# Two-layer Flamingo-style attention network with ternary-weight feed-forward blocks

A Trainium2 kernel in Tile, and a series of changes to it. Each change is traced through the code, then its result is given.

For four batches of 512 rows, the kernel runs a top-k adjacency layer and a Hadamard-rotated ternary feed-forward layer, then a sixteen-head attention layer and a second ternary feed-forward layer. Python generators interleave the work: while `alone[0]` is true batch 0's first layer shares the engines with weight loading, and afterwards `attention(first)` runs in front while `before(b)` and `last_weights()` are stepped behind it. TensorE does matmuls and transposes into three PSUM pools, VectorE does most of the elementwise work and the top-k rounds, ScalarE evacuates and applies table functions, and GpSimd, Sync and ScalarE issue the DMAs. Rotated keys and folded output weights go to DRAM tiles and are loaded again per head pair. The framework orders conflicting reads and writes of a tile by semaphores, except that two TensorE instructions get queue order only, and a tile waits at its first write until a slot of its tag is free.

## The inputs

The reference program's inputs, by name, type and shape:

~~~text
x: float32 [4, 512, 512]
ctx_512: float32 [4, 512, 128]
g_xattn: float32 [2]
g_ffn: float32 [2]
L0_xattn_Wq: float32 [128, 128]
L0_xattn_Wk: float32 [128, 128]
L0_xattn_gamma_raw: float32 []
L0_ffn_w_gate: float32 [2048, 512]
L0_ffn_w_up: float32 [2048, 512]
L0_ffn_w_down: float32 [512, 2048]
L1_xattn_Wq: float32 [2048, 512]
L1_xattn_w_kc_q: float32 [16, 128, 384]
L1_xattn_w_kc_kv: float32 [16, 128, 128]
L1_xattn_W_qr: float32 [16, 384, 64]
L1_xattn_W_kr: float32 [16, 128, 64]
L1_xattn_Wo: float32 [512, 2048]
L1_ffn_w_norm: float32 [512]
L1_ffn_w_gv: float32 [4096, 512]
L1_ffn_w_out: float32 [512, 2048]
~~~

## The kernel

This version passes the check below.

~~~python
import math
from contextlib import ExitStack
import concourse.bass as bass
import concourse.tile as tile
from concourse import mybir
from concourse.masks import make_identity
from concourse._compat import with_exitstack
F32 = mybir.dt.float32
BF = mybir.dt.bfloat16
AF = mybir.ActivationFunctionType
ALU = mybir.AluOpType
AX = mybir.AxisListType
P = 128
B, S, D = 4, 512, 512
NT = S // P
NC = D // P
FF = 2048
NF = FF // P
DC = 128
NH = 16
DQ = 384
TOPK = max(1, int(S * 0.3))
SIM_SCALE = 1.0 / (math.sqrt(32.0) * 4.0)
EPS = 1e-5
MAGIC = 12582912.0
GONE = -3.0e38
F8 = mybir.dt.float8e4
@with_exitstack
def flamingo_kernel(
    ctx: ExitStack,
    tc: tile.TileContext,
    x, cx, cxT, g_x, g_f, gamma_raw,
    wq0T, wk0T, gateT, upT, downT,
    wqh, wkcq, wkckv, wqr, wkr, woT,
    w_norm, gvT, outT,
    had, cosq, sinq, cosk, sink,
    out,
):
    nc = tc.nc
    const = ctx.enter_context(tc.tile_pool(name="const", bufs=1))
    small = ctx.enter_context(tc.tile_pool(name="small", bufs=4))
    xp = ctx.enter_context(tc.tile_pool(name="xp", bufs=8))
    dram = ctx.enter_context(tc.tile_pool(name="dram", bufs=1, space=bass.MemoryType.DRAM))
    bp = ctx.enter_context(tc.tile_pool(name="bg", bufs=1))
    hp = ctx.enter_context(tc.tile_pool(name="heads", bufs=2))
    wp = ctx.enter_context(tc.tile_pool(name="attn", bufs=2))
    ps = ctx.enter_context(tc.tile_pool(name="ps", bufs=4, space=bass.MemoryType.PSUM))
    pst = ctx.enter_context(tc.tile_pool(name="pst", bufs=2, space=bass.MemoryType.PSUM))
    psb = ctx.enter_context(tc.tile_pool(name="psb", bufs=2, space=bass.MemoryType.PSUM))
    def mm_ps(name):
        return ps.tile([P, 512], F32, tag="mm", name=name)
    def tr_ps(name):
        return pst.tile([P, 4, P], F32, tag="tr", name=name)
    alone = [True]
    turn_of = {"tr": 0, "big": 0, "front": 0}
    def mine(kind, every):
        turn_of[kind] += 1
        return not alone[0] or turn_of[kind] % every == 0
    def bg_ps(name):
        return psb.tile([P, 512], F32, tag="bg", name=name)
    def gate_ps(name):
        return mm_ps(name) if alone[0] else bg_ps(name)
    def bg_tr(name, dt=F32):
        if mine("tr", 4):
            return psb.tile([P, 4, P], dt, tag="bg", name=name)
        return pst.tile([P, 4, P], dt, tag="tr", name=name)
    def two_k(tag, bufs, name):
        return bp.tile([P, 512], F32, tag=tag, name=name, bufs=bufs)
    def front_t(name):
        if mine("front", 2):
            return two_k("front", 3, name)
        return wp.tile([P, 512], F32, tag="pp", name=name, bufs=7)
    def gate_t(name):
        if alone[0]:
            return wp.tile([P, 512], F32, tag="ro", name=name, bufs=7)
        return two_k("gate", 2, name)
    def back_t(name):
        return two_k("back", 2, name)
    def big(name):
        turn_of["big"] += 1
        if not alone[0] or turn_of["big"] % 5 in (1, 3, 0):
            return bp.tile([P, FF], F32, tag="big", name=name, bufs=3)
        t = wp.tile([P, NT, S], F32, tag="pT", name=name)
        return t.rearrange("p j s -> p (j s)")
    ident = const.tile([P, P], F32, tag="ident", name="ident")
    make_identity(nc, ident)
    identb = const.tile([P, P], BF, tag="identb", name="identb")
    nc.vector.tensor_copy(identb, ident)
    ones = const.tile([P, P], F32, tag="ones", name="ones")
    nc.vector.memset(ones, 1.0)
    magic = const.tile([P, 2], F32, tag="magic", name="magic")
    nc.vector.memset(magic[:, 0:1], MAGIC)
    nc.vector.memset(magic[:, 1:2], -MAGIC)
    had_sb = const.tile([P, P], F32, tag="had", name="had_sb")
    nc.scalar.dma_start(had_sb, had)
    wqk = const.tile([P, 2, DC], F32, tag="wqk", name="wqk")
    nc.scalar.dma_start(wqk[:, 0, :], wq0T)
    nc.scalar.dma_start(wqk[:, 1, :], wk0T)
    cos_q = const.tile([P, 3, S], F32, tag="cosq", name="cos_q")
    sin_q = const.tile([P, 3, S], F32, tag="sinq", name="sin_q")
    gx_raw = const.tile([P, 5], F32, tag="graw", name="gx_raw")
    nc.scalar.dma_start(gx_raw[:, 0:2], g_x.partition_broadcast(P))
    nc.scalar.dma_start(gx_raw[:, 2:4], g_f.partition_broadcast(P))
    nc.scalar.dma_start(gx_raw[:, 4:5], gamma_raw.partition_broadcast(P))
    gt = const.tile([P, 4], F32, tag="gt", name="gt")
    nc.scalar.activation(gt, gx_raw[:, 0:4], AF.Tanh)
    tgx0, tgx1, tgf0, tgf1 = (gt[:, i : i + 1] for i in range(4))
    gam = const.tile([P, 1], F32, tag="gam", name="gam")
    nc.scalar.activation(gam, gx_raw[:, 4:5], AF.Sigmoid)
    c_keep = const.tile([P, 1], F32, tag="ck", name="c_keep")
    nc.vector.tensor_scalar(c_keep, gam, -1.0, 1.0, ALU.mult, ALU.add)
    nc.vector.tensor_tensor(c_keep, c_keep, tgx0, ALU.mult)
    c_new = const.tile([P, 1], F32, tag="cn", name="c_new")
    nc.vector.tensor_scalar(c_new, gam, 0.5, tgx0, ALU.mult, ALU.mult)
    def drain(gen):
        try:
            while True:
                next(gen)
        except StopIteration as e:
            return e.value
    def rsqrt_cols(v, n, name):
        w = small.tile([P, n], F32, tag="rs_w", name=f"w_{name}")
        r = small.tile([P, n], F32, tag="rs_r", name=f"r_{name}")
        t = small.tile([P, n], F32, tag="rs_t", name=f"t_{name}")
        nc.vector.tensor_scalar(w, v, EPS, None, ALU.add)
        nc.scalar.activation(t, w, AF.Sqrt)
        nc.vector.reciprocal(r, t)
        nc.vector.tensor_tensor(t, r, r, ALU.mult)
        nc.vector.tensor_tensor(t, t, w, ALU.mult)
        nc.vector.tensor_scalar(t, t, -0.5, 1.5, ALU.mult, ALU.add)
        nc.vector.tensor_tensor(r, r, t, ALU.mult)
        return r
    def ln_stats(tiles, name):
        k = len(tiles)
        st = small.tile([P, k, 6], F32, tag=f"ln_st{k}", name=f"st_{name}")
        mv = small.tile([P, k, 2], F32, tag=f"ln_mv{k}", name=f"mv_{name}")
        for j, t in enumerate(tiles):
            nc.vector.bn_stats(st[:, j, :], t)
            nc.vector.bn_aggr(mv[:, j, :], st[:, j, :])
        return mv, rsqrt_cols(mv[:, :, 1], k, name)
    def ln_tile(dst, src, j, mv, r):
        nc.vector.tensor_scalar(
            dst, src, mv[:, j, 0:1], r[:, j : j + 1], ALU.subtract, ALU.mult
        )
    def scales(amax, mul, name):
        m = small.tile([P, 1], F32, tag="as_m", name=f"m_{name}")
        nc.vector.tensor_scalar(m, amax, mul, EPS, ALU.mult, ALU.max)
        sc = small.tile([P, 1], F32, tag="as_s", name=f"s_{name}")
        nc.vector.reciprocal(sc, m)
        nc.vector.tensor_scalar(sc, sc, 127.0, mul, ALU.mult, ALU.mult)
        return m, sc
    def turned(src, dst, n, name):
        for k in range(n):
            pt = bg_tr(f"ptq_{name}_{k}", BF)
            for c in range(4):
                nc.tensor.transpose(pt[:, c, :], src[:, (4 * k + c) * P : (4 * k + c + 1) * P], identb)
            nc.scalar.copy(dst[:, 4 * k : 4 * k + 4, :], pt)
    def unmagic(dst, src):
        if alone[0]:
            nc.scalar.activation(dst, src, AF.Identity, bias=magic[:, 1:2])
        else:
            nc.vector.tensor_scalar(dst, src, MAGIC, None, ALU.subtract)
    marks = {}
    def ternary(specs, names, hold):
        found = []
        def piece(src, inner, i, name):
            t = big(f"{name}{i}")
            marks["load"] = nc.sync.dma_start(
                t if inner == 1 else t.rearrange("p (c o) -> p c o", c=inner), src(i)
            )
            return t
        for (src, inner, n, dst, count), name in zip(specs, names):
            acc = small.tile([P, n], F32, tag=f"wacc{n}", name=f"acc_{name}")
            held = []
            for i in range(n):
                t = piece(src, inner, i, f"sa_{name}")
                held.append(t)
                junk = bp.tile([P, FF], BF, tag="q", name=f"ja_{name}{i}") if hold else t
                nc.scalar.activation(junk, t, AF.Abs, accum_out=acc[:, i : i + 1])
                yield 4.0
            tot = small.tile([P, 1], F32, tag="wtot", name=f"tot_{name}")
            nc.vector.tensor_reduce(tot, acc, AX.X, ALU.add)
            pt = bg_ps(f"pt_{name}")
            marks["sum"] = nc.tensor.matmul(pt[:, 0:1], ones, tot, start=True, stop=True)
            sc = const.tile([P, 1], F32, tag=f"ws_{name}", name=f"ws_{name}")
            nc.vector.tensor_scalar(sc, pt[:, 0:1], 1.0 / count, EPS, ALU.mult, ALU.max)
            inv = const.tile([P, 1], F32, tag=f"wi_{name}", name=f"wi_{name}")
            nc.vector.reciprocal(inv, sc)
            found.append(sc)
            for i in range(n):
                t = held[i] if hold else piece(src, inner, i, f"sb_{name}")
                nc.scalar.activation(t, t, AF.Identity, scale=inv, bias=magic[:, 0:1])
                marks["sign"] = nc.scalar.activation(
                    dst(i), t, AF.Sign, bias=magic[:, 1:2], saturate=False
                )
                yield 4.0
        return found
    def feed_weights(first, name):
        wa = bp.tile([P, NC, 2 * FF], F8, tag="wa", name=f"wa_{name}")
        wd = bp.tile([P, NF, D], F8, tag="wd", name=f"wd_{name}")
        down = (downT if first else outT).rearrange("(t c p) o -> t p c o", p=P, c=4)
        last = (
            lambda i: down[i], 4, NF // 4,
            lambda i: wd[:, 4 * i : 4 * i + 4, :].rearrange("p c o -> p (c o)"), FF * D,
        )
        if first:
            rows = lambda w: (lambda i: w[i * P : (i + 1) * P, :])
            specs = [
                (rows(gateT), 1, NC, lambda i: wa[:, i, FF:], FF * D),
                (rows(upT), 1, NC, lambda i: wa[:, i, :FF], FF * D),
                last,
            ]
            sg, su, sd = yield from ternary(specs, [f"{name}g", f"{name}u", f"{name}d"], True)
        else:
            part = lambda i: slice((i % 2) * FF, (i % 2 + 1) * FF)
            specs = [
                (
                    lambda i: gvT[(i // 2) * P : (i // 2 + 1) * P, part(i)], 1, 2 * NC,
                    lambda i: wa[:, i // 2, part(i)], 2 * FF * D,
                ),
                last,
            ]
            sg, sd = yield from ternary(specs, [f"{name}v", f"{name}d"], False)
            su = sg
        gd = const.tile([P, 1], F32, tag=f"gd_{name}", name=f"gd_{name}")
        nc.vector.tensor_tensor(gd, sd, tgf0 if first else tgf1, ALU.mult)
        return wa, wd, sg, su, gd
    def woven(*gens):
        live = list(gens)
        while live:
            for gen in list(live):
                try:
                    yield next(gen)
                except StopIteration:
                    live.remove(gen)
    def gated(u, zq, wa, dg, y):
        for o in range(4):
            pg = gate_ps(f"pg_{u}_{o}")
            pu = gate_ps(f"pu_{u}_{o}")
            for pw, at in ((pg, FF + o * 512), (pu, o * 512)):
                for c in range(NC):
                    nc.tensor.matmul(
                        pw, zq[:, c, :], wa[:, c, at : at + 512],
                        start=(c == 0), stop=(c == NC - 1),
                    )
            sg = gate_t(f"sg_{u}_{o}")
            nc.scalar.activation(sg, pg, AF.Silu, scale=dg)
            nc.vector.tensor_tensor(y[:, o * 512 : (o + 1) * 512], sg, pu, ALU.mult)
            yield 0.9
    reached = []
    def tiles(name, ready, wa, back, spread):
        def gate(j):
            zq, dg, du = ready[j]
            y = big(f"ya_{name}_{j}")
            return gated(f"{name}_{j}", zq, wa, dg, y), back(j, y, du)
        def go(gen, parts):
            for _ in range(parts):
                next(gen, None)
        if not alone[0]:
            last = iter(())
            for j in range(NT):
                if j == 2:
                    reached.append(name)
                front, behind = gate(j)
                yield from woven(front, last)
                last = behind
            yield from last
            return
        front, cur = gate(0)
        drain(front)
        last = None
        for j in range(NT):
            front, after = gate(j + 1) if j + 1 < NT else (iter(()), None)
            for k in range(8 if spread else 4):
                if spread:
                    go(cur, 1)
                if k % 2 == 0 or not spread:
                    go(front, 1)
                yield 0.0
            if spread:
                if last:
                    go(last, 4)
                go(cur, 4)
            else:
                go(cur, 4)
            if last:
                drain(last)
            last, cur = cur, after
        drain(last)
        yield 0.0
    def projected(u, z, mul, wd, gd, last):
        parts = 4 if alone[0] and last else 1
        amax = small.tile([P, 1], F32, tag="amax", name=f"amaxh_{u}")
        width = FF // parts
        part = lambda t, k: t[:, k * width : (k + 1) * width]
        if parts > 1:
            am = small.tile([P, parts], F32, tag="amp", name=f"amp_{u}", bufs=1)
            for k in range(parts):
                nc.vector.tensor_reduce(
                    am[:, k : k + 1], part(z, k), AX.X, ALU.max, apply_absolute_value=True
                )
            nc.vector.tensor_reduce(amax, am, AX.X, ALU.max)
        else:
            nc.vector.tensor_reduce(amax, z, AX.X, ALU.max, apply_absolute_value=True)
        yield 2.3
        m, sc = scales(amax, mul, f"h{u}")
        q = bp.tile([P, FF], BF, tag="q", name=f"q_{u}")
        if parts == 1:
            nc.vector.tensor_scalar(z, z, sc, MAGIC, ALU.mult, ALU.add)
            yield 1.9
            unmagic(q, z)
            yield 1.3
        else:
            for k in range(parts):
                nc.vector.tensor_scalar(part(z, k), part(z, k), sc, MAGIC, ALU.mult, ALU.add)
                unmagic(part(q, k), part(z, k))
            yield 1.6
            yield 1.6
        zT = bp.tile([P, NF, P], BF, tag="zT", name=f"zT_{u}")
        turned(q, zT, 4, f"h{u}")
        col = small.tile([P, 1], F32, tag="cols", name=f"col_{u}")
        nc.vector.tensor_scalar(col, m, 1.0 / 127.0, gd, ALU.mult, ALU.mult)
        yield 0.4
        pd = bg_ps(f"pd_{u}")
        for c in range(NF):
            nc.tensor.matmul(
                pd, zT[:, c, :], wd[:, c, :], start=(c == 0), stop=(c == NF - 1)
            )
        return pd, col
    xs = {}
    FILL = 800
    def adjacency(b):
        cT = front_t(f"cT_{b}")
        nc.sync.dma_start(cT, cxT[:, b * S : (b + 1) * S])
        proj = []
        for i in range(2):
            pq = bg_ps(f"pq_{b}_{i}")
            nc.tensor.matmul(pq, wqk[:, i, :], cT, start=True, stop=True)
            t = bp.tile([P, S], F32, tag=f"qk{i}", name=f"qk{i}_{b}")
            nc.scalar.copy(t, pq)
            proj.append(t)
        qT, kT = proj
        if alone[0]:
            adj = hp.tile([P, NT, S], F32, tag="hT", name=f"adj_{b}", bufs=1)
        else:
            adj = big(f"adj_{b}").rearrange("p (j s) -> p j s", j=NT)
        rounds = (TOPK + 7) // 8
        at = (TOPK - 1) % 8
        for two in range(0, NT, 2):
            if two == (0 if alone[0] else NT - 2):
                for k in range(NT):
                    t = xp.tile([P, D], F32, tag="x", name=f"x{b}_{k}")
                    nc.sync.dma_start(t, x[(b * NT + k) * P : (b * NT + k + 1) * P, :])
                    xs[b, k] = t
            pair = range(two, two + 2)
            sims, works, m8 = {}, {}, {}
            for j in pair:
                i = f"{b}_{j}"
                psim = bg_ps(f"psim_{i}")
                nc.tensor.matmul(psim, qT[:, j * P : (j + 1) * P], kT, start=True, stop=True)
                sims[j] = gate_t(f"sim_{i}")
                nc.scalar.activation(sims[j], psim, AF.Copy, scale=SIM_SCALE)
                works[j] = back_t(f"work_{i}")
            cur = dict(sims)
            for r in range(rounds):
                with tc.high_priority(offset=-FILL):
                    for j in pair:
                        m8[j] = small.tile([P, 8], F32, tag="m8", name=f"m8_{b}_{j}_{r}")
                        nc.vector.max(m8[j], cur[j])
                yield 1.3
                with tc.high_priority(offset=-FILL):
                    if r < rounds - 1:
                        for j in pair:
                            nc.vector.match_replace(works[j], m8[j], cur[j], GONE)
                            cur[j] = works[j]
                yield 1.4
            for j in pair:
                sg = front_t(f"sig_{b}_{j}")
                nc.scalar.activation(sg, sims[j], AF.Sigmoid)
                nc.vector.scalar_tensor_tensor(
                    adj[:, j, :], sims[j], m8[j][:, at : at + 1], sg, ALU.is_ge, ALU.mult
                )
        mv, r = ln_stats([xs[b, j] for j in range(NT)], f"a{b}")
        kr = small.tile([P, NT], F32, tag="ckr", name=f"ckr_{b}")
        nc.vector.tensor_scalar(kr, r, c_keep, None, ALU.mult)
        km = small.tile([P, NT], F32, tag="ckm", name=f"ckm_{b}")
        nc.vector.scalar_tensor_tensor(km, mv[:, :, 0], -1.0, kr, ALU.mult, ALU.mult)
        nc.vector.tensor_scalar(kr, kr, 1.0, None, ALU.add)
        yield 5.0
        for j in range(NT):
            i = f"{b}_{j}"
            pt = gate_ps(f"padj_{i}").rearrange("p (k q) -> p k q", k=NT)
            for k in range(NT):
                nc.tensor.transpose(pt[:, k, :], adj[:, k, j * P : (j + 1) * P], ident)
            if alone[0]:
                nc.scalar.activation(
                    xs[b, j], xs[b, j], AF.Identity, bias=km[:, j : j + 1], scale=kr[:, j : j + 1]
                )
            else:
                nc.vector.tensor_scalar(
                    xs[b, j], xs[b, j], kr[:, j : j + 1], km[:, j : j + 1], ALU.mult, ALU.add
                )
            sym = front_t(f"sym_{i}")
            nc.vector.tensor_tensor(sym, adj[:, j, :], pt.rearrange("p k q -> p (k q)"), ALU.add)
            nc.vector.scalar_tensor_tensor(
                xs[b, j], sym, c_new, xs[b, j], ALU.mult, ALU.add
            )
            yield 2.0
    def butterfly(src, dst, pat, parts):
        s4 = src.rearrange(pat, t=2, **parts)
        d4 = dst.rearrange(pat, t=2, **parts)
        return (
            (d4[:, :, 0, :], s4[:, :, 0, :], s4[:, :, 1, :], ALU.add),
            (d4[:, :, 1, :], s4[:, :, 0, :], s4[:, :, 1, :], ALU.subtract),
        )
    def feed0(b, w):
        wa, wd, s_gate, s_up, gd = w
        quick = alone[0]
        if not quick:
            mv, r = ln_stats([xs[b, j] for j in range(NT)], f"f{b}")
            yield 4.5
        ready = []
        for j in range(NT):
            u = f"f{b}_{j}"
            n = front_t(f"n_{u}")
            h = front_t(f"h_{u}")
            if quick:
                mv, r = ln_stats([xs[b, j]], f"f{b}_{j}")
                ln_tile(n, xs[b, j], 0, mv, r)
            else:
                ln_tile(n, xs[b, j], j, mv, r)
            for src, dst, g in ((n, h, 2), (h, n, 1)):
                for args in butterfly(src, dst, "p (g t q) -> p g t q", {"g": g}):
                    (nc.vector if quick else nc.gpsimd).tensor_tensor(*args)
            pt = bg_tr(f"pn_{u}")
            for c in range(NC):
                nc.tensor.transpose(pt[:, c, :], n[:, c * P : (c + 1) * P], ident)
            hT_ = front_t(f"hT_{u}")
            nc.scalar.copy(hT_, pt.rearrange("p c q -> p (c q)"))
            pz = bg_ps(f"pza_{u}")
            for c in range(NC):
                cols = slice(c * P, (c + 1) * P)
                nc.tensor.matmul(pz[:, cols], hT_[:, cols], had_sb, start=True, stop=True)
            amax = small.tile([P, 1], F32, tag="amax", name=f"amaxa_{u}")
            nc.vector.tensor_reduce(amax, pz, AX.X, ALU.max, apply_absolute_value=True)
            yield 1.2
            m, sc = scales(amax, 1.0 / math.sqrt(D), f"a{u}")
            dg = small.tile([P, 1], F32, tag="dg", name=f"dg_{u}", bufs=6)
            nc.vector.tensor_scalar(dg, m, 1.0 / 127.0, s_gate, ALU.mult, ALU.mult)
            du = small.tile([P, 1], F32, tag="du", name=f"du_{u}", bufs=6)
            nc.vector.tensor_scalar(du, m, 1.0 / 127.0, s_up, ALU.mult, ALU.mult)
            nc.vector.tensor_scalar(h, pz, sc, MAGIC, ALU.mult, ALU.add)
            q = bp.tile([P, D], BF, tag="qa", name=f"qa_{u}")
            unmagic(q, h)
            zq = bp.tile([P, NC, P], BF, tag="zq", name=f"zq_{u}", bufs=4)
            turned(q, zq, 1, f"a{u}")
            ready.append((zq, dg, du))
            yield 2.0
        def back(j, ya, du):
            u = f"f{b}_{j}"
            yb = big(f"yb_{u}")
            for src, dst, g in ((ya, yb, 8), (yb, ya, 4), (ya, yb, 2), (yb, ya, 1)):
                for args in butterfly(src, dst, "p (g t q) -> p g t q", {"g": g}):
                    nc.vector.tensor_tensor(*args)
                    yield 1.3
            for k in range(4):
                pt = bg_tr(f"ph_{u}_{k}")
                for c in range(4):
                    at = (4 * k + c) * P
                    nc.tensor.transpose(pt[:, c, :], ya[:, at : at + P], ident)
                hT_ = back_t(f"yT_{u}_{k}")
                nc.scalar.copy(hT_, pt.rearrange("p c q -> p (c q)"))
                pz = bg_ps(f"pzh_{u}_{k}")
                for c in range(4):
                    cols = slice(c * P, (c + 1) * P)
                    nc.tensor.matmul(pz[:, cols], hT_[:, cols], had_sb, start=True, stop=True)
                nc.scalar.activation(
                    yb[:, k * 512 : (k + 1) * 512], pz, AF.Copy, scale=1.0 / math.sqrt(FF)
                )
                yield 0.3
            pd, col = yield from projected(u, yb, du, wd, gd, j == NT - 1)
            nc.vector.scalar_tensor_tensor(xs[b, j], pd, col, xs[b, j], ALU.mult, ALU.add)
            yield 0.8
        yield from tiles(f"f{b}", ready, wa, back, True)
    def feed1(b, w, wn):
        wa, wd, s_gv, _, gd = w
        xr = []
        for j in range(NT):
            if (b, j) in spilled:
                t = xp.tile([P, D], F32, tag="x", name=f"xr{b}_{j}")
                nc.sync.dma_start(t, spilled[b, j])
            else:
                t = xs[b, j]
            xr.append(t)
        mv, r = ln_stats(xr, f"g{b}")
        v = small.tile([P, NT], F32, tag="rms_v", name=f"rv_{b}")
        nc.vector.tensor_tensor(v, r, r, ALU.mult)
        nc.vector.tensor_tensor(v, v, mv[:, :, 1], ALU.mult)
        rr = rsqrt_cols(v, NT, f"rms{b}")
        quick = alone[0]
        if quick:
            cols = small.tile([P, 4, NT], F32, tag="g_cols", name=f"gc_{b}", bufs=1)
            ca, cc, ka, kc = (cols[:, k, :] for k in range(4))
            nc.vector.tensor_tensor(ca, r, rr, ALU.mult)
            nc.vector.scalar_tensor_tensor(cc, mv[:, :, 0], -1.0, ca, ALU.mult, ALU.mult)
        yield 5.5
        ready = []
        for j in range(NT):
            u = f"g{b}_{j}"
            n = front_t(f"n_{u}")
            if quick:
                nc.scalar.activation(
                    n, xr[j], AF.Identity, bias=cc[:, j : j + 1], scale=ca[:, j : j + 1]
                )
                nc.vector.tensor_tensor(n, n, wn, ALU.mult)
            else:
                ln_tile(n, xr[j], j, mv, r)
                nc.vector.scalar_tensor_tensor(xr[j], n, tgf1, xr[j], ALU.mult, ALU.add)
                nc.vector.scalar_tensor_tensor(n, n, rr[:, j : j + 1], wn, ALU.mult, ALU.mult)
            amax = small.tile([P, 1], F32, tag="amax", name=f"amaxg_{u}")
            nc.vector.tensor_reduce(amax, n, AX.X, ALU.max, apply_absolute_value=True)
            yield 2.7
            m, sc = scales(amax, 1.0, f"g{u}")
            du = small.tile([P, 1], F32, tag="du", name=f"du_{u}", bufs=6)
            nc.vector.tensor_scalar(du, m, 1.0 / 127.0, s_gv, ALU.mult, ALU.mult)
            nc.vector.tensor_scalar(n, n, sc, MAGIC, ALU.mult, ALU.add)
            q = bp.tile([P, D], BF, tag="qa", name=f"qa_{u}")
            unmagic(q, n)
            zq = bp.tile([P, NC, P], BF, tag="zq", name=f"zq_{u}", bufs=4)
            turned(q, zq, 1, f"g{u}")
            ready.append((zq, du, du))
            yield 1.8
        if quick:
            nc.vector.tensor_scalar(ka, r, tgf1, None, ALU.mult)
            nc.vector.tensor_tensor(kc, ka, mv[:, :, 0], ALU.mult)
            nc.vector.tensor_scalar(ka, ka, 1.0, None, ALU.add)
        def back(j, y, du):
            u = f"g{b}_{j}"
            if quick:
                nc.vector.tensor_scalar(
                    xr[j], xr[j], ka[:, j : j + 1], kc[:, j : j + 1], ALU.mult, ALU.subtract
                )
            pd, col = yield from projected(u, y, du, wd, gd, j == NT - 1)
            res = back_t(f"res_{u}")
            nc.vector.scalar_tensor_tensor(res, pd, col, xr[j], ALU.mult, ALU.add)
            i = b * NT + j
            nc.sync.dma_start(out[i * P : (i + 1) * P, :], res)
            yield 0.8
        yield from tiles(f"g{b}", ready, wa, back, False)
    NG = NH // 2
    kv, hT = {}, {}
    om_d, kr_d = {}, {}
    spilled = {}
    def ahead():
        cos_k = wp.tile([P, NT, DC], F32, tag="rs", name="cos_k", bufs=3)
        nc.gpsimd.dma_start(cos_k, cosk)
        sin_k = wp.tile([P, NT, DC], F32, tag="rs", name="sin_k", bufs=3)
        nc.gpsimd.dma_start(sin_k, sink)
        kvT = []
        hf = DC // 2
        for b in range(B):
            cb = wp.tile([P, NT, DC], F32, tag="qh", name=f"cb_{b}")
            nc.gpsimd.dma_start(cb, cx[b * S : (b + 1) * S, :].rearrange("(j p) d -> p j d", p=P))
            t = const.tile([P, NT, DC], F32, tag=f"kv{b}", name=f"kv_{b}")
            nc.gpsimd.tensor_tensor(t, cb, cos_k, ALU.mult)
            rt = wp.tile([P, NT, DC], F32, tag="rs", name=f"rt_{b}", bufs=3)
            nc.gpsimd.tensor_tensor(rt[:, :, :hf], cb[:, :, hf:], sin_k[:, :, :hf], ALU.mult)
            nc.gpsimd.tensor_tensor(rt[:, :, hf:], cb[:, :, :hf], sin_k[:, :, hf:], ALU.mult)
            nc.gpsimd.tensor_tensor(t, t, rt, ALU.add)
            kv[b] = t
        yield
        for h in range(NH):
            wv = hp.tile([P, DC], F32, tag="wk", name=f"wv_{h}", bufs=3)
            nc.sync.dma_start(wv, wkckv[h])
            wo = wp.tile([P, D], F32, tag="rs", name=f"wo_{h}", bufs=3)
            nc.sync.dma_start(wo, woT[h])
            po = mm_ps(f"pO_{h}")
            nc.tensor.matmul(po, wv, wo, start=True, stop=True)
            om = wp.tile([P, D], F32, tag="cxo", name=f"oms_{h}", bufs=3)
            nc.scalar.copy(om, po)
            d = dram.tile([P, D], F32, tag=f"om{h}", name=f"omd_{h}")
            nc.gpsimd.dma_start(d, om)
            om_d[h] = d
            yield
        for b in range(B):
            pt = tr_ps(f"pkv_{b}")
            for j in range(NT):
                nc.tensor.transpose(pt[:, j, :], kv[b][:, j, :], ident)
            tT = two_k("gate", 2, f"kvT_{b}") if b < 2 else hp.tile([P, S], F32, tag="om", name=f"kvT_{b}")
            nc.scalar.copy(tT, pt.rearrange("p j q -> p (j q)"))
            kvT.append(tT)
            yield
        for g in range(NG):
            wk = hp.tile([P, P], F32, tag="wk", name=f"wk_{g}", bufs=3)
            nc.sync.dma_start(wk, wkr[g])
            for b in range(B):
                pk = mm_ps(f"pk_{b}_{g}")
                nc.tensor.matmul(pk, wk, kvT[b], start=True, stop=True)
                k = wp.tile([P, S], F32, tag="cxo", name=f"krs_{b}_{g}", bufs=3)
                nc.scalar.copy(k, pk)
                d = dram.tile([P, S], F32, tag=f"kr{b}_{g}", name=f"krd_{b}_{g}")
                nc.gpsimd.dma_start(d, k)
                kr_d[b, g] = d
                yield
    def hidden_T(b):
        mv, r = ln_stats([xs[b, j] for j in range(NT)], f"q{b}")
        t = hp.tile([P, NC, S], F32, tag="hT", name=f"hT_{b}", bufs=1)
        for j in range(NT):
            n = wp.tile([P, D], F32, tag="pp", name=f"nq_{b}_{j}", bufs=7)
            ln_tile(n, xs[b, j], j, mv, r)
            pt = tr_ps(f"phT_{b}_{j}")
            for c in range(NC):
                nc.tensor.transpose(pt[:, c, :], n[:, c * P : (c + 1) * P], ident)
            nc.scalar.copy(t[:, :, j * P : (j + 1) * P], pt)
        hT[b] = t
    def query_weights(b, g):
        u = f"{b}_{g}"
        wqs = []
        for i in range(2):
            wq = hp.tile([P, NC, P], F32, tag="wq", name=f"wq_{u}_{i}")
            nc.sync.dma_start(wq, wqh[2 * g + i])
            wqs.append(wq)
        wc = hp.tile([P, 6 * P], F32, tag="wc", name=f"wc_{u}", bufs=1)
        nc.sync.dma_start(wc, wkcq[g])
        wr = hp.tile([P, 3 * P], F32, tag="wr", name=f"wr_{u}", bufs=1)
        nc.sync.dma_start(wr, wqr[g])
        return wqs, wc, wr
    def out_weights(b, g):
        oms = []
        for h in (2 * g, 2 * g + 1):
            om = hp.tile([P, D], F32, tag="om", name=f"om_{b}_{h}")
            nc.sync.dma_start(om, om_d[h])
            oms.append(om)
        return oms
    def halves(o, lhs, rhs, **flags):
        nc.tensor.matmul(o[64:, :], lhs[1], rhs[1], skip_group_check=True, **flags)
        with tc.high_priority():
            nc.tensor.matmul(o[:64, :], lhs[0], rhs[0], skip_group_check=True, **flags)
    class Pair:
        def __init__(self, b, g):
            self.b, self.g, self.u = b, g, f"{b}_{g}"
            self.qhs, self.ros, self.pps = [], {}, {}
        def head(self, i):
            pq = mm_ps(f"pqh_{self.u}_{i}")
            for c in range(NC):
                nc.tensor.matmul(
                    pq, self.wqs[i][:, c, :], hT[self.b][:, c, :],
                    start=(c == 0), stop=(c == NC - 1),
                )
            qh = wp.tile([P, S], F32, tag="qh", name=f"qh_{self.u}_{i}")
            nc.scalar.copy(qh, pq)
            self.qhs.append(qh)
        def rope(self, i):
            both = []
            for o in range(2):
                pb = mm_ps(f"pb_{self.u}_{i}_{o}")
                at = (2 * i + o) * P
                nc.tensor.matmul(
                    pb, self.wc[:, at : at + P], self.qhs[i if i < 2 else o], start=True, stop=True
                )
                both.append(pb)
            for o in range(2):
                t = o if i < 2 else 2
                ro = wp.tile([P, S], F32, tag="ro", name=f"ro_{self.u}_{i}_{o}", bufs=7)
                rs = wp.tile([P, S], F32, tag="rs", name=f"rs_{self.u}_{i}_{o}", bufs=3)
                nc.vector.tensor_tensor(ro, both[o], cos_q[:, t, :], ALU.mult)
                if i < 2:
                    nc.vector.tensor_tensor(rs, both[1 - o], sin_q[:, t, :], ALU.mult)
                else:
                    for to, fro in ((slice(0, 64), slice(64, P)), (slice(64, P), slice(0, 64))):
                        nc.vector.tensor_tensor(rs[to, :], both[o][fro, :], sin_q[to, t, :], ALU.mult)
                nc.gpsimd.tensor_tensor(ro, ro, rs, ALU.add)
                self.ros[i, o] = ro
        def rotated(self):
            wr, ros, u = self.wr, self.ros, self.u
            self.kr = wp.tile([P, S], F32, tag="kr", name=f"kr_{u}", bufs=1)
            nc.sync.dma_start(self.kr, kr_d[self.b, self.g])
            pr = mm_ps(f"pr_{u}")
            for o in range(3):
                at = 2 * o * 64
                halves(
                    pr, (wr[:, at : at + 64], wr[:, at + 64 : at + P]),
                    (ros[0, o], ros[1, o]) if o < 2 else (ros[2, 0], ros[2, 1]),
                    start=(o == 0), stop=(o == 2),
                )
            self.qr = wp.tile([P, S], F32, tag="qr", name=f"qr_{u}", bufs=1)
            nc.scalar.copy(self.qr, pr)
            self.pT = [
                wp.tile([P, NT, S], F32, tag="pT", name=f"pT_{u}_{i}") for i in range(2)
            ]
        def scores(self, j):
            pss = []
            for i in range(2):
                half = slice(64 * i, 64 * i + 64)
                p = mm_ps(f"pss_{self.u}_{i}_{j}")
                args = (p, self.qr[half, j * P : (j + 1) * P], self.kr[half, :])
                if i == 0:
                    nc.tensor.matmul(*args, start=True, stop=True)
                else:
                    with tc.high_priority():
                        nc.tensor.matmul(*args, start=True, stop=True)
                pss.append(p)
            for i in range(2):
                v = f"{self.u}_{i}_{j}"
                nm = small.tile([P, 1], F32, tag="nm", name=f"nm_{v}")
                nc.vector.tensor_reduce(nm, pss[i], AX.X, ALU.max, negate=True)
                pp = wp.tile([P, S], F32, tag="pp", name=f"pp_{v}", bufs=7)
                sm = small.tile([P, 1], F32, tag="sm", name=f"sm_{v}")
                nc.scalar.activation(pp, pss[i], AF.Exp, bias=nm, accum_out=sm)
                rs = small.tile([P, 1], F32, tag="rsm", name=f"rsm_{v}")
                nc.vector.reciprocal(rs, sm)
                nc.scalar.activation(pp, pp, AF.Copy, scale=rs)
                self.pps[i, j] = pp
        def turn(self, j):
            for i in range(2):
                pt = tr_ps(f"ppt_{self.u}_{i}_{j}")
                pp = self.pps.pop((i, j))
                for l in range(NT):
                    nc.tensor.transpose(pt[:, l, :], pp[:, l * P : (l + 1) * P], ident)
                nc.scalar.copy(self.pT[i][:, :, j * P : (j + 1) * P], pt)
        def attended(self):
            self.cxo = []
            for i in range(2):
                pc = mm_ps(f"pc_{self.u}_{i}")
                for l in range(NT):
                    nc.tensor.matmul(
                        pc, kv[self.b][:, l, :], self.pT[i][:, l, :],
                        start=(l == 0), stop=(l == NT - 1),
                    )
                cxo = wp.tile([P, S], F32, tag="cxo", name=f"cxo_{self.u}_{i}", bufs=3)
                nc.scalar.copy(cxo, pc)
                self.cxo.append(cxo)
        def added(self):
            for j in range(NT):
                po = mm_ps(f"po_{self.u}_{j}")
                for i in range(2):
                    nc.tensor.matmul(
                        po, self.cxo[i][:, j * P : (j + 1) * P], self.oms[i],
                        start=(i == 0), stop=(i == 1),
                    )
                t = xs[self.b, j]
                nc.vector.scalar_tensor_tensor(t, po, tgx1, t, ALU.mult, ALU.add)
    def begin(b, g):
        p = Pair(b, g)
        p.wqs, p.wc, p.wr = query_weights(b, g)
        return p
    def attention(first):
        order = [(b, g) for b in range(B) for g in range(NG)]
        cur = first
        for at, (b, g) in enumerate(order):
            nxt = begin(*order[at + 1]) if at + 1 < len(order) else None
            cur.oms = out_weights(b, g)
            fresh = nxt is not None and nxt.b != b
            for j in range(NT):
                cur.scores(j)
                if nxt:
                    if j == 0:
                        if fresh:
                            hidden_T(nxt.b)
                        nxt.head(0)
                    elif j == 1:
                        nxt.rope(0)
                        nxt.head(1)
                    elif j == 2:
                        nxt.rope(1)
                    else:
                        nxt.rope(2)
                if j > 1:
                    cur.turn(j - 2)
                yield b, g
            cur.turn(NT - 2)
            cur.turn(NT - 1)
            if nxt:
                nxt.rotated()
            cur.attended()
            cur.added()
            if g == NG - 1 and b < B - 1:
                for j in range(NT):
                    d = dram.tile([P, D], F32, tag=f"xd{b}_{j}", name=f"xd_{b}_{j}")
                    nc.sync.dma_start(d, xs[b, j])
                    spilled[b, j] = d
            cur = nxt
    def step(gen, parts):
        for _ in range(parts):
            next(gen, None)
    a0, early, fw = adjacency(0), ahead(), feed_weights(True, "w0")
    step(early, 1)
    w0 = None
    for k in range(NT * ((TOPK + 7) // 8)):
        step(a0, 1)
        if k >= 8 and k % 2 == 0 and w0 is None:
            try:
                next(fw)
            except StopIteration as e:
                w0 = e.value
    w0 = w0 or drain(fw)
    behind = ExitStack()
    for ins in marks.values():
        behind.enter_context(tc.issue_after(ins.ins))
    with behind:
        step(early, 20)
    nc.scalar.dma_start(cos_q, cosq)
    nc.scalar.dma_start(sin_q, sinq)
    with tc.issue_after(marks["load"].ins):
        first = begin(0, 0)
    f0 = feed0(0, w0)
    step(a0, 1)
    for _ in range(NT):
        step(a0, 1)
        step(f0, 2)
    drain(a0)
    for _ in f0:
        step(early, 1)
    drain(early)
    hidden_T(0)
    first.head(0)
    first.head(1)
    for i in range(3):
        first.rope(i)
    first.rotated()
    alone[0] = False
    w1 = []
    def before(b):
        yield from adjacency(b)
        yield from feed0(b, w0)
    def last_weights():
        w1.append((yield from feed_weights(False, "w1")))
        wn = bp.tile([P, D], F32, tag="qk0", name="wn")
        nc.sync.dma_start(wn, w_norm.partition_broadcast(P))
        w1.append(wn)
        for b in range(B - 1):
            yield from feed1(b, *w1)
    total = B * NG * NT
    per = NG * NT
    jobs = [(before(b), 230.0, b * per - NT) for b in range(1, B)]
    jobs.append((last_weights(), 260.0, total))
    job = 0
    done, spent = 0, 0.0
    for _ in attention(first):
        done += 1
        while job < len(jobs):
            gen, cost, until = jobs[job]
            start = jobs[job - 1][2] if job else 0
            want = cost * (done - start) / (until - start)
            ended = False
            while spent < want or done >= until:
                if f"g{B - 2}" in reached:
                    break
                try:
                    spent += next(gen)
                except StopIteration:
                    ended = True
                    break
            if not ended:
                break
            if done < until:
                jobs[job] = (iter(()), 0.0, until)
                break
            job, spent = job + 1, 0.0
    rest = jobs[-1][0]
    while f"g{B - 2}" not in reached:
        next(rest)
    alone[0] = True
    for _ in feed1(B - 1, *w1):
        alone[0] = False
        step(rest, 2)
        alone[0] = True
    drain(rest)
def _hadamard(n):
    import numpy as np
    h = np.ones((1, 1), np.float32)
    while h.shape[0] < n:
        h = np.block([[h, h], [h, -h]])
    return np.ascontiguousarray(h, dtype=np.float32)
def _rope(length, dim):
    import numpy as np
    inv = np.float32(1.0) / np.power(
        np.float32(10000.0), np.arange(0, dim, 2, dtype=np.float32) / np.float32(dim)
    )
    f = np.arange(length, dtype=np.float32)[:, None] * inv.astype(np.float32)[None, :]
    return (
        np.repeat(np.sin(f), 2, axis=-1).astype(np.float32),
        np.repeat(np.cos(f), 2, axis=-1).astype(np.float32),
    )
def _constants():
    import numpy as np
    sin, cos = _rope(S, DQ)
    half = DQ // 2
    sign = np.where(np.arange(DQ) < half, -1.0, 1.0).astype(np.float32)
    sin = sin * sign
    order = np.concatenate(_query_chunks())
    q = lambda t: np.ascontiguousarray(t.T[order].reshape(3, P, S).transpose(1, 0, 2))
    cosq, sinq = q(cos), q(sin)
    sin, cos = _rope(S, DC)
    sin = sin * np.where(np.arange(DC) < DC // 2, -1.0, 1.0).astype(np.float32)
    k = lambda t: np.ascontiguousarray(t.reshape(NT, P, DC).transpose(1, 0, 2))
    return {"had": _hadamard(P), "cosq": cosq, "sinq": sinq, "cosk": k(cos), "sink": k(sin)}
def _query_chunks():
    import numpy as np
    half = DQ // 2
    a, c = np.arange(P), np.arange(P, half)
    return a, a + half, c, c + half
def _pair_columns(w):
    import numpy as np
    a, a1, c, c1 = _query_chunks()
    e, o = w[0::2], w[1::2]
    return np.concatenate(
        [w_[:, :, r] for w_, r in ((e, a), (e, a1), (o, a), (o, a1), (e, c), (e, c1), (o, c), (o, c1))],
        axis=2,
    )
def _pair_rows(w):
    import numpy as np
    a, a1, c, c1 = _query_chunks()
    last = np.concatenate([c, c1])
    return np.concatenate([w_[:, r] for r in (a, a1, last) for w_ in (w[0::2], w[1::2])], axis=2)
_OUT = ((B, S, D), "float32")
def kernel(**inputs):
    import numpy as np
    import concourse.bacc as bacc
    from concourse.bass_utils import run_bass_kernel_spmd as run
    a = {k: np.asarray(v) for k, v in inputs.items()}
    feeds = {
        "x": a["x"].reshape(B * S, D),
        "cx": a["ctx_512"].reshape(B * S, DC),
        "cxT": a["ctx_512"].reshape(B * S, DC).T,
        "g_x": a["g_xattn"],
        "g_f": a["g_ffn"],
        "gamma_raw": a["L0_xattn_gamma_raw"].reshape(1),
        "wq0T": a["L0_xattn_Wq"].T,
        "wk0T": a["L0_xattn_Wk"].T,
        "gateT": a["L0_ffn_w_gate"].T,
        "upT": a["L0_ffn_w_up"].T,
        "downT": a["L0_ffn_w_down"].T,
        "wqh": a["L1_xattn_Wq"].reshape(NH, P, NC, P).transpose(0, 3, 2, 1),
        "wkcq": _pair_columns(a["L1_xattn_w_kc_q"]),
        "wkckv": a["L1_xattn_w_kc_kv"],
        "wqr": _pair_rows(a["L1_xattn_W_qr"]),
        "wkr": a["L1_xattn_W_kr"].reshape(NH // 2, 2, DC, 64).transpose(0, 2, 1, 3).reshape(NH // 2, DC, P),
        "woT": a["L1_xattn_Wo"].T.reshape(NH, P, D),
        "w_norm": a["L1_ffn_w_norm"],
        "gvT": a["L1_ffn_w_gv"].T,
        "outT": a["L1_ffn_w_out"].T,
        **_constants(),
    }
    nc = bacc.Bacc("TRN2", target_bir_lowering=False, num_devices=1)
    arrays, args = {}, {}
    for name, v in feeds.items():
        v = np.ascontiguousarray(v)
        arrays[f"in_{name}"] = v
        args[name] = nc.dram_tensor(
            f"in_{name}", v.shape, mybir.dt.from_np(v.dtype), kind="ExternalInput"
        ).ap()
    args["out"] = nc.dram_tensor(
        "out_0", (B * S, D), F32, kind="ExternalOutput"
    ).ap()
    with tile.TileContext(nc) as tc:
        flamingo_kernel(tc, **args)
    r = run(nc, [arrays], core_ids=[0])
    return r.results[0]["out_0"].reshape(B, S, D)
~~~

## The check

Each version is built for the chip and then run in the instruction-level simulator with its race detector on. The run must end, and the outputs must be finite and agree with the reference within bounds. A version can fail by a data race (a PSUM bank conflict among them), a semaphore race, a deadlock, NaN or inf, wrong values, a read of memory that it has not written, or a refusal by the build. The simulator fills memory that was never written with NaN and refuses most reads of bytes that still belong to an earlier tile. Tile gives a tile its slot at its first write; tiles of one tag take their slots in the order in which the code first writes them, while other ready work may be reordered; a deadlock over slots is found when the kernel is built.

## Change 1, to the kernel above

~~~diff
--- before.py
+++ after.py
@@ -556,7 +556,6 @@
         nc.gpsimd.dma_start(cos_k, cosk)
         sin_k = wp.tile([P, NT, DC], F32, tag="rs", name="sin_k", bufs=3)
         nc.gpsimd.dma_start(sin_k, sink)
-        kvT = []
         hf = DC // 2
         for b in range(B):
             cb = wp.tile([P, NT, DC], F32, tag="qh", name=f"cb_{b}")
@@ -582,26 +581,28 @@
             nc.gpsimd.dma_start(d, om)
             om_d[h] = d
             yield
-        for b in range(B):
-            pt = tr_ps(f"pkv_{b}")
-            for j in range(NT):
-                nc.tensor.transpose(pt[:, j, :], kv[b][:, j, :], ident)
-            tT = two_k("gate", 2, f"kvT_{b}") if b < 2 else hp.tile([P, S], F32, tag="om", name=f"kvT_{b}")
-            nc.scalar.copy(tT, pt.rearrange("p j q -> p (j q)"))
-            kvT.append(tT)
+        yield from keys(0)
+    def keys(b):
+        pt = bg_tr(f"pkv_{b}")
+        for j in range(NT):
+            nc.tensor.transpose(pt[:, j, :], kv[b][:, j, :], ident)
+        kvT = two_k("gate", 2, f"kvT_{b}")
+        nc.scalar.copy(kvT, pt.rearrange("p j q -> p (j q)"))
+        yield
+        for g in range(NG):
+            wk = hp.tile([P, P], F32, tag="wk", name=f"wk_{b}_{g}", bufs=3)
+            nc.sync.dma_start(wk, wkr[g])
+            pk = gate_ps(f"pk_{b}_{g}")
+            nc.tensor.matmul(pk, wk, kvT, start=True, stop=True)
+            if alone[0]:
+                k = wp.tile([P, S], F32, tag="cxo", name=f"krs_{b}_{g}", bufs=3)
+            else:
+                k = front_t(f"krs_{b}_{g}")
+            nc.scalar.copy(k, pk)
+            d = dram.tile([P, S], F32, tag=f"kr{b}_{g}", name=f"krd_{b}_{g}")
+            nc.gpsimd.dma_start(d, k)
+            kr_d[b, g] = d
             yield
-        for g in range(NG):
-            wk = hp.tile([P, P], F32, tag="wk", name=f"wk_{g}", bufs=3)
-            nc.sync.dma_start(wk, wkr[g])
-            for b in range(B):
-                pk = mm_ps(f"pk_{b}_{g}")
-                nc.tensor.matmul(pk, wk, kvT[b], start=True, stop=True)
-                k = wp.tile([P, S], F32, tag="cxo", name=f"krs_{b}_{g}", bufs=3)
-                nc.scalar.copy(k, pk)
-                d = dram.tile([P, S], F32, tag=f"kr{b}_{g}", name=f"krd_{b}_{g}")
-                nc.gpsimd.dma_start(d, k)
-                kr_d[b, g] = d
-                yield
     def hidden_T(b):
         mv, r = ln_stats([xs[b, j] for j in range(NT)], f"q{b}")
         t = hp.tile([P, NC, S], F32, tag="hT", name=f"hT_{b}", bufs=1)
@@ -798,7 +799,7 @@
     for ins in marks.values():
         behind.enter_context(tc.issue_after(ins.ins))
     with behind:
-        step(early, 20)
+        step(early, 25)
     nc.scalar.dma_start(cos_q, cosq)
     nc.scalar.dma_start(sin_q, sinq)
     with tc.issue_after(marks["load"].ins):
@@ -821,7 +822,12 @@
     alone[0] = False
     w1 = []
     def before(b):
-        yield from adjacency(b)
+        k = keys(b)
+        for n, cost in enumerate(adjacency(b)):
+            yield cost
+            if n % 6 == 6 - 1:
+                step(k, 1)
+        drain(k)
         yield from feed0(b, w0)
     def last_weights():
         w1.append((yield from feed_weights(False, "w1")))
~~~

The change computes rotated keys per batch in keys(b), run inside ahead() for batch 0 and otherwise stepped at every sixth yield of adjacency(b), with kvT in the "gate" slots. Two things are to be checked: whether the first writes of kvT, sims, krs and sig in tags "gate" and "front" can proceed without a cycle, and whether kr_d[b, g] is filled before rotated() reads it.

`TOPK` is 153, so `rounds` is 20 and `adjacency(b)` yields 40 times per pair of row tiles. With `alone[0]` false, the first pair's two `sims` take both "gate" slots before the first yield, and their last read is the `scalar_tensor_tensor` after n = 39. `step(k, 1)` first runs at n = 5, where `kvT` asks for a third "gate" tile. Then g = 0 to 4 follow at n = 11, 17, 23, 29 and 35, each with a `krs` tile from `front_t`. In "front", with 3 slots, five `krs` tiles stand ahead of the first pair's `sg`.

For b = 1, `kvT` waits for a `sims` slot. That slot is freed by the `scalar_tensor_tensor`, which needs `sg`. The first write of `sg` stands behind five `krs` writes. The first `krs` copies `pk`, whose matmul reads `kvT`, so the circle is closed.

`before(b)` is exhausted at `done` = 32b − 4 and `rotated()` for (b, 0) is traced after 32b, so `kr_d[b, g]` is entered in time. Batch 1's stores can still never run.

Verdict: it deadlocks.

Result: the version deadlocked.

~~~text
DeadlockException: Deadlock detected!
Tile x2_0_5501 (needed by I-5502, InstDMACopy from kernel.py::353) is waiting for a slot of tag 'x' of pool 'xp' (bufs=8); all of that tag's slots are held by x0_0_163, x0_1_165, x0_2_167, x0_3_169, x1_0_2430, x1_1_2432, x1_2_2434, x1_3_2436.
Tile wk_1_3_2293 (needed by I-2294, InstDMACopy from kernel.py::594) is waiting for a slot of tag 'wk' of pool 'heads' (bufs=3); all of that tag's slots are held by wk_1_0_2015, wk_1_1_2087, wk_1_2_2161.
Tile kvT_1_1954 (needed by I-1955, InstTensorCopy from kernel.py::590) is waiting for a slot of tag 'gate' of pool 'bg' (bufs=2); all of that tag's slots are held by sim_1_0_1923, sim_1_1_1928.
[cut]
~~~

## Change 2, to the kernel above

~~~diff
--- before.py
+++ after.py
@@ -556,7 +556,6 @@
         nc.gpsimd.dma_start(cos_k, cosk)
         sin_k = wp.tile([P, NT, DC], F32, tag="rs", name="sin_k", bufs=3)
         nc.gpsimd.dma_start(sin_k, sink)
-        kvT = []
         hf = DC // 2
         for b in range(B):
             cb = wp.tile([P, NT, DC], F32, tag="qh", name=f"cb_{b}")
@@ -582,26 +581,28 @@
             nc.gpsimd.dma_start(d, om)
             om_d[h] = d
             yield
-        for b in range(B):
-            pt = tr_ps(f"pkv_{b}")
-            for j in range(NT):
-                nc.tensor.transpose(pt[:, j, :], kv[b][:, j, :], ident)
-            tT = two_k("gate", 2, f"kvT_{b}") if b < 2 else hp.tile([P, S], F32, tag="om", name=f"kvT_{b}")
-            nc.scalar.copy(tT, pt.rearrange("p j q -> p (j q)"))
-            kvT.append(tT)
+        yield from keys(0)
+    def keys(b):
+        pt = bg_tr(f"pkv_{b}")
+        for j in range(NT):
+            nc.tensor.transpose(pt[:, j, :], kv[b][:, j, :], ident)
+        kvT = bp.tile([P, FF], BF, tag="q", name=f"kvT_{b}").bitcast(F32)[:, 0:S]
+        nc.scalar.copy(kvT, pt.rearrange("p j q -> p (j q)"))
+        yield
+        for g in range(NG):
+            wk = hp.tile([P, P], F32, tag="wk", name=f"wk_{b}_{g}", bufs=3)
+            nc.sync.dma_start(wk, wkr[g])
+            pk = gate_ps(f"pk_{b}_{g}")
+            nc.tensor.matmul(pk, wk, kvT, start=True, stop=True)
+            if alone[0]:
+                k = wp.tile([P, S], F32, tag="cxo", name=f"krs_{b}_{g}", bufs=3)
+            else:
+                k = front_t(f"krs_{b}_{g}")
+            nc.scalar.copy(k, pk)
+            d = dram.tile([P, S], F32, tag=f"kr{b}_{g}", name=f"krd_{b}_{g}")
+            nc.gpsimd.dma_start(d, k)
+            kr_d[b, g] = d
             yield
-        for g in range(NG):
-            wk = hp.tile([P, P], F32, tag="wk", name=f"wk_{g}", bufs=3)
-            nc.sync.dma_start(wk, wkr[g])
-            for b in range(B):
-                pk = mm_ps(f"pk_{b}_{g}")
-                nc.tensor.matmul(pk, wk, kvT[b], start=True, stop=True)
-                k = wp.tile([P, S], F32, tag="cxo", name=f"krs_{b}_{g}", bufs=3)
-                nc.scalar.copy(k, pk)
-                d = dram.tile([P, S], F32, tag=f"kr{b}_{g}", name=f"krd_{b}_{g}")
-                nc.gpsimd.dma_start(d, k)
-                kr_d[b, g] = d
-                yield
     def hidden_T(b):
         mv, r = ln_stats([xs[b, j] for j in range(NT)], f"q{b}")
         t = hp.tile([P, NC, S], F32, tag="hT", name=f"hT_{b}", bufs=1)
@@ -798,7 +799,7 @@
     for ins in marks.values():
         behind.enter_context(tc.issue_after(ins.ins))
     with behind:
-        step(early, 20)
+        step(early, 25)
     nc.scalar.dma_start(cos_q, cosq)
     nc.scalar.dma_start(sin_q, sinq)
     with tc.issue_after(marks["load"].ins):
@@ -821,7 +822,12 @@
     alone[0] = False
     w1 = []
     def before(b):
-        yield from adjacency(b)
+        k = keys(b)
+        for n, cost in enumerate(adjacency(b)):
+            yield cost
+            if n % 6 == 6 - 1:
+                step(k, 1)
+        drain(k)
         yield from feed0(b, w0)
     def last_weights():
         w1.append((yield from feed_weights(False, "w1")))
~~~

The change computes rotated keys per batch in keys(b), stepped within adjacency(b) after batch 0, with kvT an F32 view of a "q" tile. Two things are to be checked: whether every read of kvT ends without needing a later "q" tile from projected(), and whether krs tiles, sharing "front" with sig, are released and stored to kr_d[b, g] before rotated() loads them.

The tag "q" has one slot, and its other writers are `junk` in `ternary` and `q` in `projected()`. For batch 0, `fw` is exhausted before `step(early, 25)`, whose 16 heads and 9 steps of `keys(0)` all precede `f0`. For b ≥ 1 the nine steps fall at n = 5, 11, to 53 of the 85 yields of `adjacency(b)`; the previous `feed0` is traced before them and `feed0(b)` after `drain(k)`. No "q" tile is first written between `kvT` and its eighth matmul, so none of its reads waits for a later one.

In "front" the order is five `krs`, two `sg`, three `krs`, two `sg`. Each `krs` is stored in its own step and each `sg` is read at once by `scalar_tensor_tensor`, so every slot is freed by code already written. In "bg" the first five `pk` tiles precede the second pair's `psim`, whose `sims` need the first pair finished.

`before(b)` ends at `done` = 32b − 4, and `rotated()` for (b, 0) is traced after 32b. Store and load name the same DRAM tile `d`, so the load waits for the store.

Verdict: it passes the check.

Result: the version passed the check.

## Change 3, on top of change 2

~~~diff
--- before.py
+++ after.py
@@ -586,7 +586,7 @@
         pt = bg_tr(f"pkv_{b}")
         for j in range(NT):
             nc.tensor.transpose(pt[:, j, :], kv[b][:, j, :], ident)
-        kvT = bp.tile([P, FF], BF, tag="q", name=f"kvT_{b}").bitcast(F32)[:, 0:S]
+        kvT = two_k("gate", 2, f"kvT_{b}")
         nc.scalar.copy(kvT, pt.rearrange("p j q -> p (j q)"))
         yield
         for g in range(NG):
@@ -825,8 +825,9 @@
         k = keys(b)
         for n, cost in enumerate(adjacency(b)):
             yield cost
-            if n % 6 == 6 - 1:
-                step(k, 1)
+            if n % 4 == 4 - 1:
+                with tc.high_priority(offset=-800):
+                    step(k, 1)
         drain(k)
         yield from feed0(b, w0)
     def last_weights():
~~~

The change moves kvT from the "q" tile to the "gate" slots and steps keys(b) at every fourth yield of adjacency(b) under a priority offset of -800. Two things are to be checked: whether kvT can obtain a "gate" slot without depending on a sig tile ordered behind krs in "front", and whether rotated() loads kr_d[b, g] only after its store.

With `alone[0]` false, `sims[j]` comes from `two_k("gate", 2, name)`, and the first pair's two tiles fill "gate" before n = 0. They are read last by the `scalar_tensor_tensor` after the 20 rounds, past n = 39. The condition `n % 4 == 4 - 1` puts `kvT` at n = 3 and g = 0 to 7 at n = 7, 11, 15, 19, 23, 27, 31 and 35. All eight `krs` tiles therefore come before the first pair's `sg` in "front", which has 3 slots. The offset of -800 ranks ready work; tiles of one tag keep the code's order of first writes.

For b = 1, `kvT` needs a "gate" slot, and both are held by `sims`. Their release needs the `scalar_tensor_tensor`, which reads `sg`. `sg` is ninth behind the `krs` tiles, and the first of those copies a `pk` whose matmul reads `kvT`. Each link waits for the next, and none can start. The "wk" tag stops too: three loaded `wk` tiles wait for matmuls on `kvT`, and the fourth finds no slot.

Every `kr_d[b, g]` is entered before `rotated()` is traced, but batch 1's stores stay behind `kvT`.

Verdict: it deadlocks.

Result: the version deadlocked.

~~~text
DeadlockException: Deadlock detected!
Tile x2_0_5525 (needed by I-5526, InstDMACopy from kernel.py::353) is waiting for a slot of tag 'x' of pool 'xp' (bufs=8); all of that tag's slots are held by x0_0_163, x0_1_165, x0_2_167, x0_3_169, x1_0_2454, x1_1_2456, x1_2_2458, x1_3_2460.
Tile wk_1_3_2157 (needed by I-2158, InstDMACopy from kernel.py::594) is waiting for a slot of tag 'wk' of pool 'heads' (bufs=3); all of that tag's slots are held by wk_1_0_2003, wk_1_1_2023, wk_1_2_2089.
Tile kvT_1_1948 (needed by I-1949, InstTensorCopy from kernel.py::590) is waiting for a slot of tag 'gate' of pool 'bg' (bufs=2); all of that tag's slots are held by sim_1_0_1923, sim_1_1_1928.
[cut]
~~~

## Change 4, on top of change 2

~~~diff
--- before.py
+++ after.py
@@ -76,7 +76,17 @@
         return two_k("gate", 2, name)
     def back_t(name):
         return two_k("back", 2, name)
+    lent = []
     def big(name):
+        place = lent.pop(0) if lent else None
+        if place == "h":
+            t = hp.tile([P, NC, S], F32, tag="hT", name=name, bufs=1)
+            return t.rearrange("p c s -> p (c s)")
+        if place == "t":
+            t = wp.tile([P, NT, S], F32, tag="pT", name=name)
+            return t.rearrange("p j s -> p (j s)")
+        if place == "b":
+            return bp.tile([P, FF], F32, tag="big", name=name, bufs=3)
         turn_of["big"] += 1
         if not alone[0] or turn_of["big"] % 5 in (1, 3, 0):
             return bp.tile([P, FF], F32, tag="big", name=name, bufs=3)
@@ -176,7 +186,10 @@
                 t = piece(src, inner, i, f"sa_{name}")
                 held.append(t)
                 junk = bp.tile([P, FF], BF, tag="q", name=f"ja_{name}{i}") if hold else t
-                nc.scalar.activation(junk, t, AF.Abs, accum_out=acc[:, i : i + 1])
+                if not hold:
+                    nc.vector.tensor_reduce(acc[:, i : i + 1], t, AX.X, ALU.add, apply_absolute_value=True)
+                else:
+                    nc.scalar.activation(junk, t, AF.Abs, accum_out=acc[:, i : i + 1])
                 yield 4.0
             tot = small.tile([P, 1], F32, tag="wtot", name=f"tot_{name}")
             nc.vector.tensor_reduce(tot, acc, AX.X, ALU.add)
@@ -266,6 +279,8 @@
                 last = behind
             yield from last
             return
+        if spread:
+            lent.extend("btbhtbbt")
         front, cur = gate(0)
         drain(front)
         last = None
@@ -556,6 +571,7 @@
         nc.gpsimd.dma_start(cos_k, cosk)
         sin_k = wp.tile([P, NT, DC], F32, tag="rs", name="sin_k", bufs=3)
         nc.gpsimd.dma_start(sin_k, sink)
+        kvT = []
         hf = DC // 2
         for b in range(B):
             cb = wp.tile([P, NT, DC], F32, tag="qh", name=f"cb_{b}")
@@ -799,7 +815,7 @@
     for ins in marks.values():
         behind.enter_context(tc.issue_after(ins.ins))
     with behind:
-        step(early, 25)
+        step(early, 20)
     nc.scalar.dma_start(cos_q, cosq)
     nc.scalar.dma_start(sin_q, sinq)
     with tc.issue_after(marks["load"].ins):
@@ -825,8 +841,9 @@
         k = keys(b)
         for n, cost in enumerate(adjacency(b)):
             yield cost
-            if n % 6 == 6 - 1:
-                step(k, 1)
+            if n % 6 == 5:
+                with tc.high_priority(offset=-FILL // 4):
+                    step(k, 1)
         drain(k)
         yield from feed0(b, w0)
     def last_weights():
~~~

The change places batch 0's ya and yb tiles through lent, moves one absolute sum to VectorE, lowers the priority of keys(b) and leaves part of keys(0) to run beside f0. Two things are to be checked: whether each "hT", "pT" and "big" slot lent is released by its earlier holder without a cycle, and whether kvT's last read precedes the next "q" tile's first write.

`lent.extend("btbhtbbt")` runs once, in `f0`, and eight `big` calls use it up: `ya` 0 b, `ya` 1 t, `yb` 0 b, `ya` 2 h, `yb` 1 t, `ya` 3 b, `yb` 2 b, `yb` 3 t. The one "hT" slot was held by `adj`, last read in `a0`, which is drained before; `hidden_T(0)` follows `f0`. In "pT", 2 slots, `yb` 3 is first written at j = 3, after `drain(last)` finished tile 1's `back`. In "big", 3 slots, `yb` 2 and `ya` 3 are first written at j = 2, after tile 0's `back` was drained. The weight tiles before them belong to `fw`, which is exhausted before `f0`. Every wait is for reads already written, so there is no cycle.

`step(early, 20)` covers 16 heads, `kvT` and g = 0 to 2. The steps g = 3 to 7 follow the first five yields at j = 0. Tile 0's `q` is first written by `unmagic` at the end of j = 1. For b ≥ 1, `keys(b)` ends at n = 53, before `feed0(b)`.

The VectorE sum leaves `t` unchanged, and without `hold` the pieces are loaded again.

Verdict: it passes the check.

Result: the version passed the check.

## Change 5, on top of change 4

~~~diff
--- before.py
+++ after.py
@@ -1,5 +1,5 @@
 import math
-from contextlib import ExitStack
+from contextlib import ExitStack, nullcontext
 import concourse.bass as bass
 import concourse.tile as tile
 from concourse import mybir
@@ -24,6 +24,7 @@
 EPS = 1e-5
 MAGIC = 12582912.0
 GONE = -3.0e38
+U16 = mybir.dt.uint16
 F8 = mybir.dt.float8e4
 @with_exitstack
 def flamingo_kernel(
@@ -160,6 +161,9 @@
         nc.vector.tensor_scalar(sc, sc, 127.0, mul, ALU.mult, ALU.mult)
         return m, sc
     def turned(src, dst, n, name):
+        if n > 1 and not alone[0]:
+            nc.sync.dma_start_transpose(dst, src)
+            return
         for k in range(n):
             pt = bg_tr(f"ptq_{name}_{k}", BF)
             for c in range(4):
@@ -186,10 +190,7 @@
                 t = piece(src, inner, i, f"sa_{name}")
                 held.append(t)
                 junk = bp.tile([P, FF], BF, tag="q", name=f"ja_{name}{i}") if hold else t
-                if not hold:
-                    nc.vector.tensor_reduce(acc[:, i : i + 1], t, AX.X, ALU.add, apply_absolute_value=True)
-                else:
-                    nc.scalar.activation(junk, t, AF.Abs, accum_out=acc[:, i : i + 1])
+                nc.scalar.activation(junk, t, AF.Abs, accum_out=acc[:, i : i + 1])
                 yield 4.0
             tot = small.tile([P, 1], F32, tag="wtot", name=f"tot_{name}")
             nc.vector.tensor_reduce(tot, acc, AX.X, ALU.add)
@@ -246,7 +247,7 @@
                     yield next(gen)
                 except StopIteration:
                     live.remove(gen)
-    def gated(u, zq, wa, dg, y):
+    def gated(u, zq, wa, dg, y, am=None):
         for o in range(4):
             pg = gate_ps(f"pg_{u}_{o}")
             pu = gate_ps(f"pu_{u}_{o}")
@@ -258,13 +259,21 @@
                     )
             sg = gate_t(f"sg_{u}_{o}")
             nc.scalar.activation(sg, pg, AF.Silu, scale=dg)
-            nc.vector.tensor_tensor(y[:, o * 512 : (o + 1) * 512], sg, pu, ALU.mult)
+            yo = y[:, o * 512 : (o + 1) * 512]
+            if am is None:
+                nc.vector.tensor_tensor(yo, sg, pu, ALU.mult)
+            else:
+                nc.vector.tensor_tensor_reduce(yo, sg, pu, 1.0, 0.0, ALU.mult, ALU.abs_max, am[:, o : o + 1])
             yield 0.9
     reached = []
     def tiles(name, ready, wa, back, spread):
         def gate(j):
             zq, dg, du = ready[j]
             y = big(f"ya_{name}_{j}")
+            am = None
+            if not spread:
+                am = small.tile([P, 4], F32, tag="amp", name=f"am_{name}_{j}", bufs=2)
+                return gated(f"{name}_{j}", zq, wa, dg, y, am), back(j, y, (du, am))
             return gated(f"{name}_{j}", zq, wa, dg, y), back(j, y, du)
         def go(gen, parts):
             for _ in range(parts):
@@ -305,10 +314,15 @@
         yield 0.0
     def projected(u, z, mul, wd, gd, last):
         parts = 4 if alone[0] and last else 1
+        am = None
+        if isinstance(mul, tuple):
+            mul, am = mul
         amax = small.tile([P, 1], F32, tag="amax", name=f"amaxh_{u}")
         width = FF // parts
         part = lambda t, k: t[:, k * width : (k + 1) * width]
-        if parts > 1:
+        if am is not None:
+            nc.vector.tensor_reduce(amax, am, AX.X, ALU.max, apply_absolute_value=True)
+        elif parts > 1:
             am = small.tile([P, parts], F32, tag="amp", name=f"amp_{u}", bufs=1)
             for k in range(parts):
                 nc.vector.tensor_reduce(
@@ -571,7 +585,6 @@
         nc.gpsimd.dma_start(cos_k, cosk)
         sin_k = wp.tile([P, NT, DC], F32, tag="rs", name="sin_k", bufs=3)
         nc.gpsimd.dma_start(sin_k, sink)
-        kvT = []
         hf = DC // 2
         for b in range(B):
             cb = wp.tile([P, NT, DC], F32, tag="qh", name=f"cb_{b}")
~~~

The change transposes q by DMA when alone[0] is false, takes feed1's absolute maxima in gated() through tensor_tensor_reduce, and returns the weight sum to ScalarE. Two things are to be checked: whether dma_start_transpose fills zT[:, c, :] with the transpose of q's c-th 128-column block, and whether am in the "amp" slots holds all four maxima until projected() reads them.

`turned` takes the DMA path only for n > 1 with `alone[0]` false, so for `q` of shape [128, 2048] into `zT` of shape [128, 16, 128]. Both are BF, a 2-byte type, the destination is in SBUF, 128 partitions is a multiple of 16, and Sync issues it. These are among the conditions that the Trainium skill's page "DMA: Bandwidth & Descriptors" sets for a DMA transpose. The data it moves matters only in a run, and the build does not get that far.

The tag "amp" of pool `small` is asked for in two ways. In batch 0's `feed0`, `alone[0]` is true and tile 3 is the last, and `mul` is the plain `du`. So `parts` is 4, and `projected()` calls `small.tile` with `bufs=1`. All of `f0` is traced before `attention` starts.

Later `last_weights()` reaches `feed1(0)`, which calls `tiles` with `spread` false. Its `gate(0)` asks for "amp" with `bufs=2`. Tiles of one tag share one set of `bufs` slots, so a tag has a single count, and 2 contradicts 1. The build refuses the tile before `gated()` writes a maximum into it.

Verdict: the build refuses it.

Result: the version was refused by the build.

~~~text
AssertionError: In a pool, same tags must have the same bufs, align_bytes and offset, but bufs 2 != 1 or align_bytes 32 != 32 or offset None != None for amp
  line 868, in last_weights: yield from feed1(b, *w1)
  line 578, in feed1: yield from tiles(f"g{b}", ready, wa, back, False)
  line 286, in tiles: front, behind = gate(j)
  line 275, in gate: am = small.tile([P, 4], F32, tag="amp", name=f"am_{name}_{j}", bufs=2)
~~~
